# A change to a kernel

A Trainium2 kernel in raw Bass. Each change is traced through the code before it is run; then its result is given, and at the end why.

## The inputs

The reference program's inputs, by name, type and shape:

~~~text
x: float32 [8, 256, 128]
ctx_1024: float32 [8, 256, 128]
g_xattn: float32 [2]
g_ffn: float32 [2]
L0_xattn_igate_w: float32 [8, 384]
L0_xattn_igate_b: float32 [8]
L0_xattn_fgate_w: float32 [8, 384]
L0_xattn_fgate_b: float32 [8]
L0_xattn_ln_scale: float32 [128]
L0_ffn_gate_w: float32 [128, 8]
L0_ffn_w1: float32 [8, 128, 512]
L0_ffn_w3: float32 [8, 128, 512]
L0_ffn_w2: float32 [8, 512, 128]
L1_xattn_Wq: float32 [128, 128]
L1_xattn_bq: float32 [128]
L1_xattn_Wk: float32 [128, 128]
L1_xattn_bk: float32 [128]
L1_xattn_Wv: float32 [128, 128]
L1_xattn_bv: float32 [128]
L1_xattn_We: float32 [8, 128, 128]
L1_xattn_be: float32 [8, 128]
L1_xattn_Wo: float32 [128, 128]
L1_xattn_bo: float32 [128]
L1_ffn_router_weight: float32 [16, 128]
L1_ffn_e_bias: float32 [16]
L1_ffn_gate_w: float32 [16, 64, 128]
L1_ffn_up_w: float32 [16, 64, 128]
L1_ffn_down_w: float32 [16, 128, 64]
L1_ffn_sh_gate_w: float32 [128, 128]
L1_ffn_sh_up_w: float32 [128, 128]
L1_ffn_sh_down_w: float32 [128, 128]
~~~

## The kernel

This version passes the check below. Parts that the changes do not touch are left out, as marked.

~~~python
from contextlib import ExitStack
import concourse.bass as bass
from concourse import mybir
P = 128
B, S, D = 8, 256, 128
T = B * S
NT = T // P
CH = S // P
H0, DH0 = 8, 16
VW = DH0 + 1
BH = B * H0
E0, F0 = 8, 512
FC0 = F0 // P
NBLK = (2 * T + E0 * (P - 1)) // P
NBLK += NBLK % 2
H1, DH1 = 16, 8
HG, HJ = 4, 4
ST = P // HJ
NU = 2 * CH * HG
SM = 3 * DH1
EO = 8
E1, I1, K1 = 16, 64, 4
# ... lines 23 to 25 left out
TT = 512
LN_EPS = 1e-5
NORM_EPS = 1e-6
NEG = -1.0e30
LOWEST = -3.0e38
ALU = mybir.AluOpType
ACT = mybir.ActivationFunctionType
AX = mybir.AxisListType
# ... lines 34 to 37 left out
U32 = mybir.dt.uint32
def layout(widths):
    at, out = 0, {}
    for name, w in widths:
        out[name] = (at, at + w)
        at += w
    return out, at
CONST, NCONST = layout([
    ("ident", P), ("future", P), ("before", P), ("of_seq", B), ("neg_of_head", H0),
    ("of_head", H0), ("quarter_of_head", H0), ("quarter_block", H0 * VW), ("block_start", NT),
    ("not_first", P), ("block_index", NBLK * E0), ("rev8", E0), ("rev16", E1),
    ("query_lo", 1), ("key_lo", 1), ("expert_cols", (FC1 - 1) * P),
])
PARAM, NPARAM = layout([
    ("gwq", 2 * H0), ("gwk", 2 * H0), ("gwv", 2 * H0), ("gate_b", 2), ("ln_scale", D), ("gates", 4),
    ("router0", E0), ("router1", E1), ("e_bias", E1), ("bq", HG), ("bk", HG), ("bv", D),
    ("wv", D), ("wo", D), ("be", EO), ("bo", D),
])
def rd(ap):
    return ap.bitcast(F32R)
class Chain:
    def __init__(self, eng, sem):
        self.eng, self.sem, self.base, self.n, self.turn, self.per = eng, sem, 0, 0, None, 0
    def enter(self, turn, per):
        self.base, self.n, self.turn, self.per = self.base + self.n, 0, turn, per
    def leave(self, turns):
        assert self.n == self.per, (self.n, self.per)
        self.base, self.n, self.turn = self.base + turns * self.per, 0, None
    def value(self):
        return self.base + self.n if self.turn is None else self.turn * self.per + (self.base + self.n)
    def link(self, ins):
        ins.then_inc(self.sem, 1)
        self.n += 1
        self.eng.wait_ge(self.sem, self.value())
def ge(eng, sem, value):
    if not (isinstance(value, int) and value <= 0):
        eng.wait_ge(sem, value)
def pipelined(eng, n, stages, extra=None, peel=0):
    least, most = min(lag for _, lag in stages), max(lag for _, lag in stages)
    first = most + peel
    def turn(k, parity):
        for stage, lag in stages:
            if not isinstance(k, int) or 0 <= k - lag < n + (stage is extra):
                stage(k - lag, (parity - lag) % 2)
    passes = (n + least - first) // 2
    for k in range(least, first):
        turn(k, k % 2)
    with eng.Fori(0, passes) as it:
        for i in range(2):
            turn(it * 2 + (first + i), (first + i) % 2)
    for k in range(first + 2 * passes, n + most):
        turn(k, k % 2)
def turns(eng, n, ahead, behind, peel, turn):
    first = behind + peel
    passes = (n - ahead - first) // 2
    for k in range(-ahead, first):
        turn(k, k % 2)
    with eng.Fori(0, passes) as it:
        for i in range(2):
            turn(it * 2 + (first + i), (first + i) % 2)
    for k in range(first + 2 * passes, n + behind):
        turn(k, k % 2)
def among(b, n):
    return not isinstance(b, int) or 0 <= b < n
def loads(b, i, units):
    return units * (b // 2 + 1) if isinstance(b, int) else (b - i) * (units // 2) + units
def build(nc, a, scr_x, scr_y, out, stage=9):
    es = ExitStack()
    with es:
        def sb(name, shape, dt=F32, stack=es):
            return stack.enter_context(nc.sbuf_tensor(name, shape, dt))
        def sem(name):
            return es.enter_context(nc.semaphore(name))
        ps = [es.enter_context(nc.psum_tensor(f"bank{i}", [P, 512], F32)) for i in range(4)]
        pw = [es.enter_context(nc.psum_tensor(f"wide{i}", [P, 1024], F32)) for i in range(2)]
# ... lines 113 to 115 left out
        xn = sb("xn", [P, NT, D])
# ... lines 117 to 124 left out
        def C(name):
            return con[:, CONST[name][0]:CONST[name][1]]
        def A(name):
            return par[:, PARAM[name][0]:PARAM[name][1]]
        ffn = ExitStack()
        wh = sb("w13h", [P, 2 * E0 * F0], F32, ffn)
        wl = sb("w13l", [P, 2 * E0 * F0], F32, ffn)
        ml = ExitStack()
        wst = [sb(f"wst{i}", [P, F0], F32, ml) for i in range(2)]
        zero = sb("zero", [P, P], F32, ml)
        vaug = sb("vaug", [P, NT, H0 * VW], F32, ml)
        num = sb("num", [P, NT, H0 * VW], F32, ml)
        gwc = sb("gwc", [P, 2 * H0], F32, ml)
        lnsg = sb("lnsg", [P, D], F32, ml)
        ident_bf = sb("ident_bf", [P, P], BF16, ml)
        future_bf = sb("future_bf", [P, 4, P], BF16, ml)
# ... lines 141 to 148 left out
        LS = [sb(f"LS{i}", [P, 3 * P], F32, ml) for i in range(2)]
# ... lines 150 to 158 left out
        mo = ExitStack()
        w2 = sb("w2", [P, E0 * F0], F32, mo)
        rt = sb("rt", [P, 8, NT * E0], F32, mo)
        sm = sb("sm", [P, 8, NT], F32, mo)
        ex = sb("ex", [P, 4, E0], F32, mo)
        cmpb = sb("cmpb", [P, NBLK * E0], F32, mo)
        routed = sb("routed", [P, NT * E0], BF16, mo)
        slot = sb("slot", [P, 2, NT], U32, mo)
        share = sb("share", [P, 2, NT], F32, mo)
        bcol = sb("bcol", [1, 2, NBLK], F32, mo)
        boff = sb("boff", [1, NBLK], I32, mo)
        xg = [sb(f"xg{i}", [P, D], F32, mo) for i in range(2)]
        xgh = [sb(f"xgh{i}", [P, P], F32, mo) for i in range(2)]
        xgl = [sb(f"xgl{i}", [P, P], F32, mo) for i in range(2)]
        sg = [sb(f"sg{i}", [P, F0], F32, mo) for i in range(2)]
        hb = [sb(f"hb{i}", [P, F0], F32, mo) for i in range(2)]
        hT = [sb(f"hT{i}", [P, F0], F32, mo) for i in range(2)]
        yb = [sb(f"yb{i}", [P, D], F32, mo) for i in range(2)]
        gy = [sb(f"gy{i}", [P, NT, D], F32, mo) for i in range(2)]
        mo.close()
        ffn.close()
        at3 = ExitStack()
        Kd = [sb(f"Kd{i}", [P, HG, HJ, S], F32, at3) for i in range(2)]
        Qd = sb("Qd", [P, HG, HJ, S], F32, at3)
        vp = [sb(f"vp{i}", [P, CH, H1, ST], F32, at3) for i in range(2)]
# ... lines 184 to 205 left out
        on = sb("on", [P, CH, D], F32, at3)
# ... lines 207 to 230 left out
        s_v = sem("dve_step")
# ... lines 232 to 235 left out
        s_xn = sem("xn_ready")
# ... lines 237 to 270 left out
        s_clr = sem("scratch_cleared")
# ... lines 272 to 280 left out
        s_sc = sem("tokens_scattered")
        s_xg = [sem(f"block_tokens_{i}_loaded") for i in range(2)]
# ... lines 283 to 287 left out
        s_hb = sem("hidden_ready")
        s_H = sem("hidden_transposed_in_psum")
        s_hT = sem("hidden_transposed_copied")
        s_Y = sem("block_out_in_psum")
        s_yb = sem("block_out_copied")
        s_ys = [sem(f"block_out_{i}_stored") for i in range(2)]
        s_gy = [sem(f"tile_{t}_gathered") for t in range(NT)]
        s_x2 = sem("x2_ready")
        c_w = sem("attention_weights_loaded")
        c_wa = sem("mean_expert_ready")
        c_wp = sem("output_weights_in_psum")
        c_wc = sem("output_weights_ready")
        c_z = sem("attention_zeros_ready")
# ... lines 301 to 350 left out
        def _(sp):
            sp.dma_start(x[:], a["x_nat"].rearrange("p (t d) -> p t d", d=D)).then_inc(s_x, 16)
            sp.dma_start(con[:], a["const"]).then_inc(s_con, 16)
            sp.dma_start(par[:], a["param"]).then_inc(s_par, 16)
            sp.dma_start(ctxT[:], a["ctxT"]).then_inc(s_ctx, 16)
            sp.dma_start(vaug[:], a["vaug"].rearrange("p (t d) -> p t d", d=H0 * VW)).then_inc(s_va, 16)
            sp.wait_ge(s_zero, 1)
            sp.dma_start(scr_x.rearrange("(r p) d -> p r d", p=P),
                         zero[:].unsqueeze(1).broadcast_to([P, NBLK, D])).then_inc(s_clr, 16)
            for b in range(B):
                sp.wait_ge(s_gT, b // 2 + 1)
                for k in range(2):
                    sp.dma_start(g64[b * H0:(b + 1) * H0, k, :],
                                 xn_gates(xn)[k * H0:(k + 1) * H0, b * S:(b + 1) * S]).then_inc(s_g64, 16)
            with sp.Fori(0, B // 2) as it:
                for i in range(2):
                    sp.wait_ge(s_free, it * 2 + (i + 1))
                    sp.dma_start(ctS[i][:], a["ctxT"][:, bass.ds((it * 2 + i) * S, S)]).then_inc(s_ct[i], 16)
                    for u in (2 * i, 2 * i + 1):
                        sp.wait_ge(s_wl, it * 4 + (u + 1))
                        sp.dma_start(wst[u % 2][:], a["w13"][:, bass.ds((it * 4 + u) * F0, F0)])\
                            .then_inc(s_w[u % 2], 16)
            if stage == 1:
                sp.wait_ge(s_x1, 1)
                sp.dma_start(out.rearrange("p (t d) -> p t d", d=D), x[:]).then_inc(s_out, 16)
                sp.wait_ge(s_out, 16)
                sp.wait_ge(s_clr, 16)
                return
            sp.wait_ge(s_x1, 1)
            sp.wait_ge(s_wl, 2 + 2 * E0)
            sp.wait_ge(s_clr, 16)
            sp.dma_start(w2[:], a["w2"]).then_inc(s_w2, 16)
            sp.wait_ge(s_sc, 16 * 2 * NT)
            def load_block(j, i):
                ge(sp, s_T, j - 1)
                sp.dma_start(xg[i][:], scr_x[bass.ds(j * P, P), :]).then_inc(s_xg[i], 16)
            pipelined(sp, NBLK, [(load_block, 0)], peel=2)
            if stage == 2:
                sp.wait_ge(s_x2, NT)
                sp.dma_start(out.rearrange("p (t d) -> p t d", d=D), x[:]).then_inc(s_out, 16)
                sp.wait_ge(s_out, 16)
                return
            sp.wait_ge(s_yb, NBLK)
            for dst, name in ((wqs, "wqs"), (wks, "wks")):
                sp.dma_start(dst[:], a[name]).then_inc(c_w, 16)
            sp.dma_start(we[:], a["we"].rearrange("p (e d) -> p e d", d=D)).then_inc(c_w, 16)
            sp.wait_ge(c_z, 5)
            def place(k, i):
                if among(k + 1, B):
                    ge(sp, c_V, k)
                    sp.dma_start(ctS[1 - i][:], a["ctxT"][:, bass.ds((k + 1) * S, S)]).then_inc(c_ct[1 - i], 16)
                    sp.wait_ge(c_ks, k + 2)
                    for j in range(HJ):
                        rows = slice(j * ST, (j + 1) * ST)
                        sp.dma_start(Kd[1 - i][rows, :, j, :], Kn[rows, :, :]).then_inc(c_kd[1 - i], 16)
                ge(sp, c_P2, k * NU)
                if among(k + 1, B):
                    sp.dma_start(Kst[1 - i][:], Kn[:]).then_inc(c_kst[1 - i], 16)
                if among(k, B):
                    sp.wait_ge(c_q2, k * 2 + 2)
                    for j in range(HJ):
                        rows = slice(j * ST, (j + 1) * ST)
                        sp.dma_start(Qd[rows, :, j, :], Q2[rows, :, :]).then_inc(c_qd, 16)
            turns(sp, B, 1, 0, 2, place)
            sp.wait_ge(s_x3, B)
# ... lines 416 to 427 left out
        def ln_stats(dve, v, src, k, eps=LN_EPS):
            for t in range(NT):
                dve.bn_stats(st[:, t, :], src[:, t, :]).then_inc(v.sem, 1)
            v.n += NT
            dve.wait_ge(v.sem, v.value())
            v.link(dve.tensor_tensor(lnw[:, 0, :], st[:, :, 1], st[:, :, 4], ALU.add))
            v.link(dve.tensor_scalar(lnw[:, 0, :], lnw[:, 0, :], 0.5, None, ALU.mult))
            v.link(dve.tensor_tensor(lnw[:, 1, :], st[:, :, 1], st[:, :, 4], ALU.subtract))
            v.link(dve.tensor_tensor(lnw[:, 1, :], lnw[:, 1, :], lnw[:, 1, :], ALU.mult))
            v.link(dve.tensor_tensor(lnw[:, 2, :], st[:, :, 2], st[:, :, 5], ALU.add))
            v.link(dve.tensor_scalar(lnw[:, 2, :], lnw[:, 2, :], 1.0 / D, eps, ALU.mult, ALU.add))
            dve.scalar_tensor_tensor(out=lnw[:, 3, :], in0=lnw[:, 1, :], scalar=0.25, in1=lnw[:, 2, :],
                                     op0=ALU.mult, op1=ALU.add).then_inc(s_var, 1)
            dve.wait_ge(s_var, k)
            dve.wait_ge(s_pow, k)
            v.link(dve.tensor_tensor(lnw[:, 5, :], lnw[:, 4, :], lnw[:, 4, :], ALU.mult))
            v.link(dve.tensor_tensor(lnw[:, 5, :], lnw[:, 5, :], lnw[:, 3, :], ALU.mult))
            v.link(dve.tensor_scalar(lnw[:, 5, :], lnw[:, 5, :], -0.5, 1.5, ALU.mult, ALU.add))
            v.link(dve.tensor_tensor(lnw[:, 6, :], lnw[:, 5, :], lnw[:, 4, :], ALU.mult))
        def ln_apply(dve, dst, src, sem):
            for t in range(NT):
                dve.tensor_scalar(dst[:, t, :], src[:, t, :], lnw[:, 0, t:t + 1], lnw[:, 6, t:t + 1],
                                  ALU.subtract, ALU.mult).then_inc(sem, 1)
        def ln_power(act, ch, k):
            act.wait_ge(s_var, k)
            ch.link(act.activation(lnw[:, 4, :], lnw[:, 3, :], ACT.Ln))
            act.activation(lnw[:, 4, :], lnw[:, 4, :], ACT.Exp, scale=-0.5).then_inc(s_pow, 1)
        def pick(dve, v, val, eq, sel, top, first, rev, m, n):
            wide = lambda t: t.unsqueeze(2).broadcast_to([P, m, n])
            v.link(dve.tensor_reduce(top, val, AX.X, ALU.max))
            v.link(dve.tensor_tensor(eq, val, wide(top), ALU.is_equal))
            v.link(dve.tensor_tensor(eq, eq, rev.unsqueeze(1).broadcast_to([P, m, n]), ALU.mult))
            v.link(dve.tensor_reduce(first, eq, AX.X, ALU.max))
            v.link(dve.tensor_tensor(sel, eq, wide(first), ALU.is_equal))
            v.link(dve.scalar_tensor_tensor(out=val, in0=sel, scalar=NEG, in1=val, op0=ALU.mult, op1=ALU.add))
        @block.vector
        def _(dve):
            v = Chain(dve, s_v)
            dve.memset(zero[:], 0.0).then_inc(s_zero, 1)
            dve.wait_ge(s_x, 16)
            ln_stats(dve, v, x, 1)
# ... lines 469 to 471 left out
            dve.tensor_copy(ident_bf[:], C("ident")).then_inc(s_bc, 1)
            dve.tensor_copy(future_bf[:], C("future").unsqueeze(1).broadcast_to([P, 4, P])).then_inc(s_bc, 1)
            dve.tensor_copy(rd(dlt[:]), C("of_head").unsqueeze(2).broadcast_to([P, H0, P])).then_inc(s_bc, 1)
            dve.tensor_copy(before_bf[:], C("before")).then_inc(s_bc, 1)
            dve.memset(ones_bf[:], 1.0).then_inc(s_bc, 1)
            dve.memset(ahl[:, 2 * P:], 1.0).then_inc(s_bc, 1)
            dve.tensor_tensor(gwc[:], A("gwk"), A("gwv"), ALU.add).then_inc(s_bc, 1)
            dve.wait_ge(s_tg, 1)
            dve.tensor_scalar(lnsg[:], A("ln_scale"), tg[:, 0:1], None, ALU.mult).then_inc(s_bc, 1)
            dve.wait_ge(s_bc, 8)
            for i in range(4):
                dve.wait_ge(s_tr, i + 1)
                dve.tensor_copy(xT[:, bass.ts(i, 512)], ps[i][:]).then_inc(s_xT, 1)
            IG, FG, AZ, EZ, L, LF, CS, AA, MM, ONE = range(10)
            g = lambda i: g64[:, i, :]
            dve.memset(g(ONE), 1.0).then_inc(s_v, 1)
            v.n += 1
            dve.wait_ge(s_g64, 16 * 2 * B)
# ... lines 490 to 505 left out
            dve.tensor_tensor(rd(Rm[:]), mhl[:].unsqueeze(1).broadcast_to([P, H0, S]),
                              C("neg_of_head").unsqueeze(2).broadcast_to([P, H0, S]), ALU.mult).then_inc(s_bc, 1)
            dve.wait_ge(s_wps, 4)
            dve.tensor_copy(wT[:], ps[0][:, 0:4 * BH].rearrange("p (c r) -> p c r", r=BH)).then_inc(s_wT, 1)
# ... lines 510 to 512 left out
            def prepare(it, i):
                b = it * 2 + i
                dve.wait_ge(s_free, it * 2 + (i + 1))
                dve.tensor_scalar(rd(LS[i][:]), ahl[:], con[:, bass.ds(CONST["of_seq"][0] + b, 1)], None,
                                  ALU.mult).then_inc(s_ls, 1)
                dve.tensor_tensor(Ks[i][:].rearrange("p (h d) -> p h d", d=DH0),
                                  vh(vaug[:, b * CH, :])[:, :, 0:DH0],
                                  wT[:, 0, bass.ds(b * H0, H0)].unsqueeze(2).broadcast_to([P, H0, DH0]),
                                  ALU.mult).then_inc(s_ks, 1)
            with dve.Fori(0, B // 2) as it:
                for i in range(2):
                    prepare(it, i)
                for u in range(4):
# ... lines 526 to 531 left out
                    if c == 0:
                        dve.wait_ge(s_st, it * 2 + (i + 1))
                        dve.tensor_tensor(stm[:], ps[1][:, 0:H0 * VW], C("quarter_block"), ALU.mult).then_inc(s_stm, 1)
                        dve.wait_ge(s_PV, it * 4 + (u + 3))
                        dve.tensor_copy(num[:, b * CH, :], ps[0][:, 0:H0 * VW]).then_inc(s_num, 1)
                    else:
                        dve.wait_ge(s_I, it * 2 + (i + 1))
# ... lines 539 to 542 left out
                        dve.wait_ge(s_PV, it * 4 + (u + 3))
                        dve.tensor_tensor(num[:, b * CH + 1, :], tmp[:], ps[0][:, 0:H0 * VW], ALU.add).then_inc(s_num, 1)
            dve.wait_ge(s_num, NT)
            n4 = num[:].rearrange("p t (h w) -> p (t h) w", w=VW)
# ... lines 547 to 556 left out
            v.n += NT
            dve.wait_ge(s_v, v.value())
            v.link(dve.tensor_tensor(xn[:], xn[:], lnsg[:].unsqueeze(1).broadcast_to([P, NT, D]), ALU.mult))
            dve.tensor_tensor(x[:], x[:], xn[:], ALU.add).then_inc(s_x1, 1)
            dve.wait_ge(s_x1, 1)
            if stage == 1:
                return
            dve.wait_ge(s_wl, 2 + 2 * E0)
            dve.wait_ge(s_clr, 16)
            ln_stats(dve, v, x, 3)
            ln_apply(dve, xn, x, s_xn)
            te = lambda t: t.rearrange("p (t e) -> p t e", e=E0)
            tile1 = lambda t: t.unsqueeze(2).broadcast_to([P, NT, E0])
            pr, eq, s1, s2, tc, inc, pos, one = (rt[:, i, :] for i in range(8))
            dve.memset(one, 1.0).then_inc(s_v, 1)
            v.n += 1
            dve.wait_ge(s_lg, 1)
            lg = pw[0][:, 0:NT * E0]
            v.link(dve.tensor_reduce(sm[:, 0, :], te(lg), AX.X, ALU.max))
            dve.tensor_tensor(te(pr), te(lg), tile1(sm[:, 0, :]), ALU.subtract).then_inc(s_lx, 1)
            dve.wait_ge(s_ex, 1)
            v.link(dve.tensor_reduce(sm[:, 0, :], te(eq), AX.X, ALU.add))
# ... lines 579 to 581 left out
            pick(dve, v, te(pr), te(eq), te(s2), sm[:, 3, :], sm[:, 4, :], C("rev8"), NT, E0)
            dve.tensor_tensor(routed[:], s1, s2, ALU.add).then_inc(s_ro, 1)
            v.link(dve.tensor_tensor(sm[:, 4, :], sm[:, 2, :], sm[:, 3, :], ALU.add))
            v.link(dve.reciprocal(sm[:, 5, :], sm[:, 4, :]))
            v.link(dve.tensor_scalar(sm[:, 5, :], sm[:, 5, :], tg[:, 1:2], None, ALU.mult))
            for k in range(2):
                v.link(dve.tensor_tensor(share[:, k, :], sm[:, 2 + k, :], sm[:, 5, :], ALU.mult))
            et = lambda t: t.rearrange("p (e t) -> p e t", t=NT)
            dve.wait_ge(s_rk, 1)
            v.link(dve.tensor_copy(et(tc), ps[0][:, P:2 * P].rearrange("p (t e) -> p e t", e=E0)))
            v.link(dve.tensor_tensor_scan(inc, C("not_first"), tc, 0.0, ALU.mult, ALU.add))
            v.link(dve.tensor_tensor(et(pos), et(inc)[:, :, NT - 1].unsqueeze(2).broadcast_to([P, E0, NT]),
                                     C("block_start").unsqueeze(1).broadcast_to([P, E0, NT]), ALU.is_gt))
# ... lines 595 to 601 left out
            for k, s in enumerate((s1, s2)):
                v.link(dve.tensor_tensor(eq, s, pos, ALU.mult))
                v.link(dve.tensor_reduce(sm[:, 6 + k, :], te(eq), AX.X, ALU.add))
                dve.tensor_copy(slot[:, k, :], sm[:, 6 + k, :]).then_inc(s_sl, 1)
            b3 = lambda t: t.rearrange("p (j e) -> p j e", e=E0)
            v.link(dve.tensor_tensor(b3(cmpb[0:1, :]), b3(C("block_index")[0:1, :]),
# ... lines 608 to 611 left out
            def split_tokens(j, i):
                dve.wait_ge(s_T, j + 1)
                ge(dve, s_U, j - 1)
                dve.tensor_copy(rd(xgh[i][:]), ps[0][:, 0:P]).then_inc(s_xp, 1)
                dve.wait_ge(s_xp, j * 2 + 1)
                dve.tensor_tensor(rd(xgl[i][:]), ps[0][:, 0:P], xgh[i][:], ALU.subtract).then_inc(s_xp, 1)
            def hidden(j, i):
                dve.wait_ge(s_U, j + 1)
                dve.wait_ge(s_sg, j + 1)
                ge(dve, s_H, j - 1)
                dve.tensor_tensor(hb[i][:], sg[i][:], pw[1][:, i * F0:(i + 1) * F0], ALU.mult).then_inc(s_hb, 1)
            def block_out(j, i):
                dve.wait_ge(s_Y, j + 1)
                if isinstance(j, int):
                    ge(dve, s_ys[i], 16 * (j // 2))
                else:
                    dve.wait_ge(s_ys[i], (j - i) * 8)
                dve.tensor_copy(yb[i][:], ps[3][:, 0:P]).then_inc(s_yb, 1)
            pipelined(dve, NBLK, [(split_tokens, -1), (hidden, 0), (block_out, 2)], peel=2)
            def prepare_attention():
                for i in range(2):
                    dve.memset(Kd[i][:], 0.0).then_inc(c_z, 1)
                    dve.memset(vp[i][:], 0.0).then_inc(c_z, 1)
                dve.memset(Qd[:], 0.0).then_inc(c_z, 1)
                dve.memset(mp[:], 0.0).then_inc(c_z, 1)
                dve.wait_ge(c_z, 6)
                for i in range(2):
                    dve.memset(vp[i][:, :, :, DH1:DH1 + 1], 1.0).then_inc(c_z, 1)
                dve.wait_ge(c_z, 8)
                v.link(dve.tensor_scalar(bqs[:], A("bq"), float(DH1) ** -0.5, None, ALU.mult))
                dve.wait_ge(c_w, 48)
                v.link(dve.tensor_reduce(wem[:], we[:].rearrange("p e d -> p d e"), AX.X, ALU.add))
                v.link(dve.tensor_scalar(wem[:], wem[:], tg[:, 2:3], 1.0 / EO, ALU.mult, ALU.mult))
                v.link(dve.tensor_reduce(bem[:], A("be"), AX.X, ALU.add))
                v.link(dve.tensor_scalar(bem[:], bem[:], tg[:, 2:3], 1.0 / EO, ALU.mult, ALU.mult))
                dve.tensor_copy(bemb[:], bem[:, 0:1].broadcast_to([P, P])).then_inc(c_wa, 1)
                dve.wait_ge(c_wp, 1)
                dve.tensor_copy(wc[:], ps[0][:, 0:P]).then_inc(c_wc, 1)
                dve.scalar_tensor_tensor(out=cb[:], in0=A("bo"), scalar=tg[:, 2:3], in1=ps[0][:, P:2 * P],
                                         op0=ALU.mult, op1=ALU.add).then_inc(c_wc, 1)
                dve.wait_ge(c_wc, 2)
            if stage > 2:
                prepare_attention()
            for t in range(NT):
                dve.wait_ge(s_gy[t], 32)
                dve.scalar_tensor_tensor(out=xn[:, t, :], in0=gy[0][:, t, :], scalar=share[:, 0, t:t + 1],
                                         in1=x[:, t, :], op0=ALU.mult, op1=ALU.add).then_inc(s_v, 1)
                v.n += 1
                dve.wait_ge(s_v, v.value())
                dve.scalar_tensor_tensor(out=x[:, t, :], in0=gy[1][:, t, :], scalar=share[:, 1, t:t + 1],
                                         in1=xn[:, t, :], op0=ALU.mult, op1=ALU.add).then_inc(s_x2, 1)
            dve.wait_ge(s_x2, NT)
            if stage == 2:
                return
            ln_stats(dve, v, x, 4)
            ln_apply(dve, xn, x, s_xn)
            dve.wait_ge(s_xn, 3 * NT)
            v.link(dve.tensor_tensor(x[:], x[:], cb[:].unsqueeze(1).broadcast_to([P, NT, D]), ALU.add))
            def take_max(b, n):
                c, g, half = n // 8, n // 2 % 4, n % 2
                dve.wait_ge(c_P1, b * NU + (n + 1))
                h = g * HJ + half * 2
                dve.tensor_reduce(mx[:, c, h:h + 2], pw[0][:, half * 512:(half + 1) * 512]
                                  .rearrange("p (j t) -> p j t", t=S), AX.X, ALU.max).then_inc(c_R, 1)
            def split_max(b):
                dve.wait_ge(c_R, b * NU + NU)
                ge(dve, c_MT, b)
                col = lambda k: mp[:].rearrange("p c g (j r) -> p c (g j) r", r=ST)[:, :, :, SM + k]
                dve.tensor_scalar(rd(col(0)), mx[:], -1.0, None, ALU.mult).then_inc(c_mp, 1)
                dve.wait_ge(c_mp, b * 2 + 1)
                dve.scalar_tensor_tensor(out=rd(col(1)), in0=mx[:], scalar=-1.0, in1=col(0),
                                         op0=ALU.mult, op1=ALU.subtract).then_inc(c_mp, 1)
            def add_values(b, i):
                dve.wait_ge(c_V, b + 1)
                ge(dve, c_PV, (b - 1) * HG)
                dve.tensor_tensor(vp[i][:, :, :, 0:DH1],
                                  ps[0][:, 0:CH * D].rearrange("p (c h d) -> p c h d", h=H1, d=DH1),
                                  A("bv").rearrange("p (h d) -> p h d", d=DH1).unsqueeze(1).broadcast_to([P, CH, H1, DH1]),
                                  ALU.add).then_inc(c_vp, 1)
            def add_max(b, i):
                dve.wait_ge(c_MT, b + 1)
                dve.wait_ge(c_qs, b + 1)
                ge(dve, c_qd, b * 64)
                for k in range(2):
                    dve.tensor_tensor(rd(Q2[:, 2 * k:2 * k + 2, :]), Qs[i][:, 2 * k:2 * k + 2, :],
                                      ps[k][:].rearrange("p (g s) -> p g s", s=S), ALU.add).then_inc(c_q2, 1)
            def normalize(b, i):
                dve.wait_ge(c_OT, b + 1)
                for c in range(CH):
                    o = ps[2 + c][:].rearrange("p (h r) -> p h r", r=ST)
                    dve.reciprocal(rec[:, c, :], o[:, :, DH1]).then_inc(c_rec, 1)
                dve.wait_ge(c_rec, b * 2 + 2)
                ge(dve, c_nT, b)
                for c in range(CH):
                    o = ps[2 + c][:].rearrange("p (h r) -> p h r", r=ST)
                    dve.tensor_tensor(on[:, c, :].rearrange("p (h d) -> p h d", d=DH1), o[:, :, 0:DH1],
                                      rec[:, c, :].unsqueeze(2).broadcast_to([P, H1, DH1]), ALU.mult).then_inc(c_on, 1)
            def residual3(b, i):
                dve.wait_ge(c_Y, b + 1)
                dve.tensor_tensor(x[:, bass.ds(b * CH, CH), :], x[:, bass.ds(b * CH, CH), :],
                                  ps[3][:, 0:CH * D].rearrange("p (c d) -> p c d", d=D), ALU.add).then_inc(s_x3, 1)
# ... lines 713 to 733 left out
            for i in range(4):
                at = slice(i * 512, (i + 1) * 512)
                dve.wait_ge(s_xT, 13 + i)
                v.link(dve.tensor_copy(rd(xTh[:, at]), xT[:, at]))
                dve.tensor_tensor(rd(xTl[:, at]), xT[:, at], xTh[:, at], ALU.subtract).then_inc(d_xT, 1)
            SC, SB, MK, EQ, SEL, ACC = (r1[:, i, :] for i in range(6))
            te = lambda t: t.rearrange("p (t e) -> p t e", e=E1)
# ... lines 741 to 745 left out
            W = [r4[:, i, :] for i in range(12)]
# ... lines 747 to 800 left out
        def _(act):
# ... lines 802 to 805 left out
            for i in range(4):
                act.wait_ge(s_gps, i + 1)
                bank = (pw[0][:, 0:512], pw[0][:, 512:1024], pw[1][:, 0:512], pw[1][:, 512:1024])[i]
                act.activation(xn_gates(xn)[:, i * 512:(i + 1) * 512], bank[0:2 * H0, :], ACT.Copy).then_inc(s_gT, 1)
            IG, FG, AZ, EZ, L, LF, CS, AA, MM, ONE = range(10)
            g = lambda i: g64[:, i, :]
# ... lines 812 to 835 left out
            ln_power(act, ch, 3)
            for i in range(4):
                act.wait_ge(s_tr, 5 + i)
                act.activation(xT[:, i * 512:(i + 1) * 512], ps[i][:], ACT.Copy).then_inc(s_xT, 1)
            act.wait_ge(s_lx, 1)
            act.activation(rt[:, 1, :], rt[:, 0, :], ACT.Exp).then_inc(s_ex, 1)
            def silu(j, i):
                act.wait_ge(s_G, j + 1)
                ge(act, s_hb, j - 1)
                act.activation(sg[i][:], pw[0][:, i * F0:(i + 1) * F0], ACT.Silu).then_inc(s_sg, 1)
            def copy_hidden(j, i):
                act.wait_ge(s_H, j + 1)
                ge(act, s_Y, j - 1)
                act.activation(hT[i][:], ps[1 + i][:], ACT.Copy).then_inc(s_hT, 1)
            pipelined(act, NBLK, [(silu, 0), (copy_hidden, 1)], peel=2)
            if stage == 2:
                return
            ln_power(act, ch, 4)
            for i in range(4):
                act.wait_ge(s_tr, 9 + i)
                act.activation(xT[:, i * 512:(i + 1) * 512], ps[i][:], ACT.Copy).then_inc(s_xT, 1)
            def exponentials(b, n):
                g, c, half = n // 4, n // 2 % 2, n % 2
                act.wait_ge(c_P2, b * NU + (n + 1))
                if n % 4 == 0:
                    ge(act, c_PV, b * HG + (g - 1))
                act.activation(et3[g % 2][c][:, 2 * half:2 * half + 2, :],
                               pw[1][:, half * 512:(half + 1) * 512].rearrange("p (j s) -> p j s", s=S), ACT.Exp)\
                    .then_inc(c_X, 1)
            def copy_sums(b, k):
                act.wait_ge(c_PV, b * HG + (2 * k + 2))
                if k == 0:
                    ge(act, c_OT, b)
                act.activation(o32[:, 2 * k:2 * k + 2, :], ps[2 + k][:].rearrange("p (g s) -> p g s", s=S), ACT.Copy)\
                    .then_inc(c_O, 1)
            def copy_keys(b):
                act.wait_ge(c_K, b + 1)
                ge(act, c_ks, b)
                for g in range(HG):
                    act.activation(k32[:, g, :], ps[g // 2][:, g % 2 * S:(g % 2 + 1) * S], ACT.Identity,
                                   bias=A("bk")[:, g:g + 1]).then_inc(c_k32, 1)
                act.wait_ge(c_k32, b * HG + HG)
                act.activation(rd(khi[:]), k32[:], ACT.Copy, scale=C("key_lo")).then_inc(c_khi, 1)
            def copy_queries(b):
                act.wait_ge(c_Q, b + 1)
                ge(act, c_qs, b)
                for g in range(HG):
                    act.activation(q32[:, g, :], ps[g // 2][:, g % 2 * S:(g % 2 + 1) * S], ACT.Identity,
                                   bias=bqs[:, g:g + 1], scale=float(DH1) ** -0.5).then_inc(c_q32, 1)
                act.wait_ge(c_q32, b * HG + HG)
                act.activation(rd(qhi[:]), q32[:], ACT.Copy, scale=C("query_lo")).then_inc(c_qhi, 1)
            def copy_turned(b):
                act.wait_ge(c_nT, b + 1)
                ge(act, c_Y, b)
                act.activation(onT[:], ps[2][:, 0:CH * P].rearrange("p (c s) -> p c s", s=P), ACT.Copy)\
                    .then_inc(c_nc, 1)
# ... lines 892 to 911 left out
            for i in range(4):
                act.wait_ge(s_tr, 13 + i)
                act.activation(xT[:, i * 512:(i + 1) * 512], ps[i][:], ACT.Copy).then_inc(s_xT, 1)
            act.wait_ge(d_w, 32)
            for k in range(2):
                at = slice(k * FC1 * P, (k + 1) * FC1 * P)
                act.activation(rd(guh[:, at]), graw[:, at], ACT.Copy).then_inc(d_wh, 1)
            act.wait_ge(d_lg, 1)
            act.activation(r1[:, 0, :], pw[0][:, 0:NT * E1], ACT.Exp, scale=-1.0).then_inc(d_sg, 1)
# ... lines 921 to 926 left out
        def _(pool):
# ... lines 928 to 932 left out
            with pool.Fori(0, B // 2) as it:
                for i in range(2):
# ... lines 935 to 939 left out
                    for u in (2 * i, 2 * i + 1):
                        pool.wait_ge(s_wh, it * 4 + (u + 1))
                        at = bass.ds((it * 4 + u) * F0, F0)
                        pool.tensor_tensor(rd(wl[:, at]), wst[u % 2][:], wh[:, at], ALU.subtract).then_inc(s_wl, 1)
            if stage == 1:
                return
            pool.wait_ge(s_clr, 16)
            pool.wait_ge(s_xn, 2 * NT)
            for k in range(2):
                pool.wait_ge(s_sl, k + 1)
                for t in range(NT):
                    pool.indirect_dma_start(out=scr_x, out_offset=bass.IndirectOffsetOnAxis(slot[:, k, t:t + 1], axis=0),
                                            in_=xn[:, t, :], in_offset=None).then_inc(s_sc, 16)
            def store_block(j, i):
                pool.wait_ge(s_yb, j + 1)
                pool.dma_start(scr_y[bass.ds(j * P, P), :], yb[i][:]).then_inc(s_ys[i], 16)
            pipelined(pool, NBLK, [(store_block, 0)])
            for i in range(2):
                pool.wait_ge(s_ys[i], 16 * (NBLK // 2))
            for t in range(NT):
                for k in range(2):
                    pool.indirect_dma_start(out=gy[k][:, t, :], out_offset=None, in_=scr_y,
                                            in_offset=bass.IndirectOffsetOnAxis(slot[:, k, t:t + 1], axis=0))\
                        .then_inc(s_gy[t], 16)
            if stage == 2:
                return
            def split(k, i):
                if not among(k + 1, B):
                    return
                pool.wait_ge(c_khi, k + 2)
                if among(k, B):
                    pool.wait_ge(c_kd[i], loads(k, i, 64))
                    pool.wait_ge(c_kst[i], loads(k, i, 16))
                pool.tensor_tensor(rd(Kn[:]), k32[:], khi[:], ALU.subtract).then_inc(c_ks, 1)
                pool.wait_ge(c_qhi, k + 2)
                ge(pool, c_q2, k * 2)
                pool.tensor_tensor(rd(Qs[1 - i][:]), q32[:], qhi[:], ALU.subtract).then_inc(c_qs, 1)
# ... lines 977 to 982 left out
            for k in range(2):
                at = slice(k * FC1 * P, (k + 1) * FC1 * P)
                pool.wait_ge(d_wh, k + 1)
                pool.tensor_tensor(rd(gul[:, at]), graw[:, at], guh[:, at], ALU.subtract).then_inc(d_wl, 1)
        @block.tensor
        def _(pe):
            def turn_xn(use):
                for i in range(4):
                    pe.wait_ge(s_xn, use * NT + 4 * (i + 1))
                    for k in range(4):
                        ins = pe.transpose(ps[i][:, k * P:(k + 1) * P], xn[:, 4 * i + k, :], C("ident"))
                    ins.then_inc(s_tr, 1)
# ... lines 995 to 1075 left out
            def tokens(j, i):
                ge(pe, s_xp, j * 2)
                if isinstance(j, int):
                    pe.wait_ge(s_xg[i], 16 * (j // 2 + 1))
                else:
                    pe.wait_ge(s_xg[i], (j - i) * 8 + 16)
                pe.transpose(ps[0][:, 0:P], xg[i][:], C("ident")).then_inc(s_T, 1)
            def up(j, i):
                at = pe.value_load(boff[0:1, bass.ds(j, 1)], min_val=0, max_val=(E0 - 1) * F0)
                pe.wait_ge(s_xp, j * 2 + 2)
                for bank, m, free, ready in ((pw[0], 0, s_sg, s_G), (pw[1], 1, s_hb, s_U)):
                    o = bank[:, i * F0:(i + 1) * F0]
                    ge(pe, free, j - 1)
                    hi, lo = (w[:, bass.ds(at + m * E0 * F0, F0)] for w in (wh, wl))
                    pe.matmul(o, rd(xgh[i][:]), rd(hi), start=True, stop=False)
                    pe.matmul(o, rd(xgh[i][:]), rd(lo), start=False, stop=False)
                    pe.matmul(o, rd(xgl[i][:]), rd(hi), start=False, stop=True).then_inc(ready, 1)
            def turn_hidden(j, i):
                pe.wait_ge(s_hb, j + 1)
                ge(pe, s_hT, j - 1)
                for c in range(FC0):
                    ins = pe.transpose(ps[1 + i][:, c * P:(c + 1) * P], hb[i][:, c * P:(c + 1) * P], C("ident"))
                ins.then_inc(s_H, 1)
            def down(j, i):
                at = pe.value_load(boff[0:1, bass.ds(j, 1)], min_val=0, max_val=(E0 - 1) * F0)
                pe.wait_ge(s_hT, j + 1)
                ge(pe, s_yb, j)
                for c in range(FC0):
                    ins = pe.matmul(ps[3][:, 0:P], hT[i][:, c * P:(c + 1) * P], w2[:, bass.ds(at + c * D, D)],
                                    start=(c == 0), stop=(c == FC0 - 1))
                ins.then_inc(s_Y, 1)
# ... lines 1107 to 1116 left out
            def scores_for_max(b, i, n):
                c, g, half = n // 8, n // 2 % 4, n % 2
                if n == 0:
                    pe.wait_ge(c_qs, b + 1)
                    pe.wait_ge(c_kd[i], loads(b, i, 64))
                ge(pe, c_R, b * NU + (n - 1) if n else (b - 1) * NU + (NU - 1))
                pe.matmul(pw[0][:, half * 512:(half + 1) * 512], rd(Qs[i][:, g, c * P:(c + 1) * P]),
                          rd(Kd[i][:, g, 2 * half:2 * half + 2, :]), start=True, stop=True).then_inc(c_P1, 1)
            def scores_less_max(b, i, n):
                g, c, half = n // 4, n // 2 % 2, n % 2
                if n == 0:
                    pe.wait_ge(c_qd, b * 64 + 64)
                    pe.wait_ge(c_kst[i], loads(b, i, 16))
                ge(pe, c_X, b * NU + (n - 1) if n else (b - 1) * NU + (NU - 1))
                pe.matmul(pw[1][:, half * 512:(half + 1) * 512], rd(Kst[i][:, g, c * P:(c + 1) * P]),
                          rd(Qd[:, g, 2 * half:2 * half + 2, :]), start=True, stop=True).then_inc(c_P2, 1)
# ... lines 1133 to 1145 left out
            def keys(b):
                ge(pe, c_q2, (b - 1) * 2)
                for g in range(HG):
                    ins = pe.matmul(ps[g // 2][:, g % 2 * S:(g % 2 + 1) * S], wks[:, g * P:(g + 1) * P],
                                    ctxT[:, bass.ds(b * S, S)], start=True, stop=True)
                ins.then_inc(c_K, 1)
            def queries(b):
                pe.wait_ge(c_k32, b * HG + HG)
                for g in range(HG):
                    ins = pe.matmul(ps[g // 2][:, g % 2 * S:(g % 2 + 1) * S], wqs[:, g * P:(g + 1) * P],
                                    xT[:, bass.ds(b * S, S)], start=True, stop=True)
                ins.then_inc(c_Q, 1)
            def values(b, i):
                pe.wait_ge(c_ct[i], loads(b, i, 16))
                pe.wait_ge(c_q32, min(b + 2, B) * HG if isinstance(b, int) else b * HG + 2 * HG)
                for c in range(CH):
                    ins = pe.matmul(ps[0][:, c * D:(c + 1) * D], ctS[i][:, c * P:(c + 1) * P], A("wv"),
                                    start=True, stop=True)
                ins.then_inc(c_V, 1)
            def max_rows(b):
                pe.wait_ge(c_mp, b * 2 + 2)
                pe.wait_ge(c_vp, b + 1)
                for g in range(HG):
                    for c in range(CH):
                        at = g % 2 * S + c * P
                        ins = pe.transpose(ps[g // 2][:, at:at + P], mp[:, c, g, :], C("ident"))
                ins.then_inc(c_MT, 1)
            def turn_sums(b):
                pe.wait_ge(c_O, b * 2 + 2)
                for c in range(CH):
                    for g in range(HG):
                        ins = pe.transpose(ps[2 + c][:, g * P:(g + 1) * P], o32[:, g, c * P:(c + 1) * P], C("ident"))
                ins.then_inc(c_OT, 1)
            def turn_attention(b):
                pe.wait_ge(c_on, b * 2 + 2)
                for c in range(CH):
                    ins = pe.transpose(ps[2][:, c * P:(c + 1) * P], on[:, c, :], C("ident"))
                ins.then_inc(c_nT, 1)
            def attention_out(b):
                pe.wait_ge(c_nc, b + 1)
                for c in range(CH):
                    ins = pe.matmul(ps[3][:, c * D:(c + 1) * D], onT[:, c, :], wc[:], start=True, stop=True)
                ins.then_inc(c_Y, 1)
# ... lines 1189 to 1249 left out
            def down2(it, k):
                pe.wait_ge(d_h1, it * (2 * FC1) + (k * FC1 + FC1 + 2))
                pe.wait_ge(d_h, it * (2 * (FC1 - 1)) + ((k + 1) * (FC1 - 1) + 2))
                for q in range(TT // P):
                    for c in range(FC1):
                        ins = pe.matmul(ps[2 + k][:, q * D:(q + 1) * D], hT1[k][:, c, q * P:(q + 1) * P], dn[:, c, :],
                                        start=(c == 0), stop=(c == FC1 - 1))
                ins.then_inc(d_Y, 1)
            with pe.Fori(0, T // TT // 2) as it:
# ... lines 1259 to 1264 left out
                down2(it, 1)
def xn_gates(xn):
    return xn[0:2 * H0, :, :].rearrange("p t d -> p (t d)")
def kernel(**inputs):
# ... lines 1269 to 1271 left out
    nc = bacc.Bacc("TRN2", target_bir_lowering=False, num_devices=1)
    arrays = lay_out(np, {k: np.asarray(v) for k, v in inputs.items()})
    aps = {}
    for name, arr in arrays.items():
        aps[name] = nc.dram_tensor("in_" + name, arr.shape, mybir.dt.from_np(arr.dtype), kind="ExternalInput").ap()
    out = nc.dram_tensor("out", (P, NT * D), F32, kind="ExternalOutput").ap()
    scr_x = nc.dram_tensor("scratch_x", (NBLK * P, D), F32).ap()
    scr_y = nc.dram_tensor("scratch_y", (NBLK * P, D), F32).ap()
    build(nc, aps, scr_x, scr_y, out)
    r = run(nc, [{"in_" + n: t for n, t in arrays.items()}], core_ids=[0])
    got = r.results[0]["out"]
    return np.ascontiguousarray(got.reshape(P, NT, D).transpose(1, 0, 2).reshape(B, S, D))
def lay_out(np, v):
    f = np.float32
    def tiles(t):
        return t.reshape(NT, P, D).transpose(1, 0, 2)
# ... lines 1288 to 1296 left out
    c["of_seq"][:] = (r[:, None] % BH) // H0 == np.arange(B)
    c["of_head"][:] = r[:, None] % H0 == np.arange(H0)
    c["neg_of_head"][:] = -1.0 * (r[:, None] % H0 == np.arange(H0))
    c["quarter_of_head"][:] = 0.25 * (r[:, None] // DH0 == np.arange(H0))
    c["quarter_block"][:] = np.repeat(0.25 * (r[:, None] // DH0 == np.arange(H0)), VW, 1)
    c["block_start"][:] = P * np.arange(NT)
    c["not_first"][:] = np.arange(P) % NT != 0
    c["block_index"][:] = np.repeat(np.arange(NBLK), E0)
    c["rev8"][:] = E0 - np.arange(E0)
    c["rev16"][:] = E1 - np.arange(E1)
    c["query_lo"][:, 0] = 1.0 * (r % ST // DH1 == 2)
    c["key_lo"][:, 0] = 1.0 * (r % ST // DH1 == 1)
    for e in range(E1):
        for row in (e, E1 + e):
# ... lines 1311 to 1317 left out
    q["gate_b"][:BH, 0] = np.tile(v["L0_xattn_igate_b"], B)
    q["gate_b"][:BH, 1] = np.tile(v["L0_xattn_fgate_b"], B)
# ... lines 1320 to 1326 left out
    for w, wt, bias in ((wqs, "L1_xattn_Wq", "bq"), (wks, "L1_xattn_Wk", "bk")):
# ... lines 1328 to 1359 left out
~~~

## The check

Each version is built for the chip and then run in the instruction-level simulator with its race detector on. The run must end, and the outputs must be finite and agree with the reference within bounds. A version can fail by a data race, a semaphore race, a deadlock, NaN or inf, wrong values, a read of memory that it has not written, or a refusal by the build. The simulator fills memory that was never written with NaN and refuses most reads of bytes that still belong to an earlier tile.

## Change 1, to the kernel above

~~~diff
--- before.py
+++ after.py
@@ -44,7 +44,7 @@
     return out, at
 CONST, NCONST = layout([
     ("ident", P), ("future", P), ("before", P), ("of_seq", B), ("neg_of_head", H0),
-    ("of_head", H0), ("quarter_of_head", H0), ("quarter_block", H0 * VW), ("block_start", NT),
+    ("of_head", H0), ("quarter_of_head", H0), ("quarter_block", H0 * VW), ("block_start", NT), ("result_row", NT),
     ("not_first", P), ("block_index", NBLK * E0), ("rev8", E0), ("rev16", E1),
     ("query_lo", 1), ("key_lo", 1), ("expert_cols", (FC1 - 1) * P),
 ])
@@ -131,7 +131,7 @@
         wl = sb("w13l", [P, 2 * E0 * F0], F32, ffn)
         ml = ExitStack()
         wst = [sb(f"wst{i}", [P, F0], F32, ml) for i in range(2)]
-        zero = sb("zero", [P, P], F32, ml)
+        zero = sb("zero", [P, D + 2], F32, ml)
         vaug = sb("vaug", [P, NT, H0 * VW], F32, ml)
         num = sb("num", [P, NT, H0 * VW], F32, ml)
         gwc = sb("gwc", [P, 2 * H0], F32, ml)
@@ -164,7 +164,6 @@
         cmpb = sb("cmpb", [P, NBLK * E0], F32, mo)
         routed = sb("routed", [P, NT * E0], BF16, mo)
         slot = sb("slot", [P, 2, NT], U32, mo)
-        share = sb("share", [P, 2, NT], F32, mo)
         bcol = sb("bcol", [1, 2, NBLK], F32, mo)
         boff = sb("boff", [1, NBLK], I32, mo)
         xg = [sb(f"xg{i}", [P, D], F32, mo) for i in range(2)]
@@ -174,7 +173,9 @@
         hb = [sb(f"hb{i}", [P, F0], F32, mo) for i in range(2)]
         hT = [sb(f"hT{i}", [P, F0], F32, mo) for i in range(2)]
         yb = [sb(f"yb{i}", [P, D], F32, mo) for i in range(2)]
-        gy = [sb(f"gy{i}", [P, NT, D], F32, mo) for i in range(2)]
+        xa = [sb(f"xa{i}", [P, NT, D + 2], F32, mo) for i in range(2)]
+        dw = sb("dw", [P, NBLK, 2], F32, mo)
+        rw = [sb(f"rw{i}", [P, 2], F32, mo) for i in range(2)]
         mo.close()
         ffn.close()
         at3 = ExitStack()
@@ -291,7 +292,10 @@
         s_Y = sem("block_out_in_psum")
         s_yb = sem("block_out_copied")
         s_ys = [sem(f"block_out_{i}_stored") for i in range(2)]
-        s_gy = [sem(f"tile_{t}_gathered") for t in range(NT)]
+        s_xa = sem("tokens_copied")
+        s_dw = sem("slot_rows_and_weights_loaded")
+        s_rw = sem("block_rows_and_weights_ready")
+        s_y2 = [sem(f"results_{t}_loaded") for t in range(4)]
         s_x2 = sem("x2_ready")
         c_w = sem("attention_weights_loaded")
         c_wa = sem("mean_expert_ready")
@@ -356,7 +360,7 @@
             sp.dma_start(vaug[:], a["vaug"].rearrange("p (t d) -> p t d", d=H0 * VW)).then_inc(s_va, 16)
             sp.wait_ge(s_zero, 1)
             sp.dma_start(scr_x.rearrange("(r p) d -> p r d", p=P),
-                         zero[:].unsqueeze(1).broadcast_to([P, NBLK, D])).then_inc(s_clr, 16)
+                         zero[:].unsqueeze(1).broadcast_to([P, NBLK, D + 2])).then_inc(s_clr, 16)
             for b in range(B):
                 sp.wait_ge(s_gT, b // 2 + 1)
                 for k in range(2):
@@ -381,12 +385,20 @@
             sp.wait_ge(s_clr, 16)
             sp.dma_start(w2[:], a["w2"]).then_inc(s_w2, 16)
             sp.wait_ge(s_sc, 16 * 2 * NT)
+            sp.dma_start(dw[:], scr_x[:, D:D + 2].rearrange("(j p) w -> p j w", p=P)).then_inc(s_dw, 16)
             def load_block(j, i):
                 ge(sp, s_T, j - 1)
-                sp.dma_start(xg[i][:], scr_x[bass.ds(j * P, P), :]).then_inc(s_xg[i], 16)
+                sp.dma_start(xg[i][:], scr_x[bass.ds(j * P, P), 0:D]).then_inc(s_xg[i], 16)
             pipelined(sp, NBLK, [(load_block, 0)], peel=2)
+            for i in range(2):
+                sp.wait_ge(s_ys[i], 16 * (NBLK // 2))
+            for q in range(4):
+                for k in range(2):
+                    at = slice(1 + k * T + q * 4 * P, 1 + k * T + (q + 1) * 4 * P)
+                    sp.dma_start(xa[k][:, 4 * q:4 * q + 4, 0:D], scr_y[at, :].rearrange("(t p) d -> p t d", p=P))\
+                        .then_inc(s_y2[q], 16)
             if stage == 2:
-                sp.wait_ge(s_x2, NT)
+                sp.wait_ge(s_x2, 4)
                 sp.dma_start(out.rearrange("p (t d) -> p t d", d=D), x[:]).then_inc(s_out, 16)
                 sp.wait_ge(s_out, 16)
                 return
@@ -585,7 +597,8 @@
             v.link(dve.reciprocal(sm[:, 5, :], sm[:, 4, :]))
             v.link(dve.tensor_scalar(sm[:, 5, :], sm[:, 5, :], tg[:, 1:2], None, ALU.mult))
             for k in range(2):
-                v.link(dve.tensor_tensor(share[:, k, :], sm[:, 2 + k, :], sm[:, 5, :], ALU.mult))
+                v.link(dve.tensor_tensor(xa[k][:, :, D + 1], sm[:, 2 + k, :], sm[:, 5, :], ALU.mult))
+                v.link(dve.tensor_scalar(xa[k][:, :, D].bitcast(U32), C("result_row"), float(k * T), None, ALU.add))
             et = lambda t: t.rearrange("p (e t) -> p e t", t=NT)
             dve.wait_ge(s_rk, 1)
             v.link(dve.tensor_copy(et(tc), ps[0][:, P:2 * P].rearrange("p (t e) -> p e t", e=E0)))
@@ -626,7 +639,10 @@
                     ge(dve, s_ys[i], 16 * (j // 2))
                 else:
                     dve.wait_ge(s_ys[i], (j - i) * 8)
-                dve.tensor_copy(yb[i][:], ps[3][:, 0:P]).then_inc(s_yb, 1)
+                dve.tensor_copy(rw[i][:], dw[:, bass.ds(j, 1), :]).then_inc(s_rw, 1)
+                dve.wait_ge(s_rw, j + 1)
+                dve.tensor_scalar(yb[i][:], ps[3][:, 0:P], rw[i][:, 1:2], None, ALU.mult).then_inc(s_yb, 1)
+            dve.wait_ge(s_dw, 16)
             pipelined(dve, NBLK, [(split_tokens, -1), (hidden, 0), (block_out, 2)], peel=2)
             def prepare_attention():
                 for i in range(2):
@@ -652,15 +668,12 @@
                 dve.wait_ge(c_wc, 2)
             if stage > 2:
                 prepare_attention()
-            for t in range(NT):
-                dve.wait_ge(s_gy[t], 32)
-                dve.scalar_tensor_tensor(out=xn[:, t, :], in0=gy[0][:, t, :], scalar=share[:, 0, t:t + 1],
-                                         in1=x[:, t, :], op0=ALU.mult, op1=ALU.add).then_inc(s_v, 1)
-                v.n += 1
-                dve.wait_ge(s_v, v.value())
-                dve.scalar_tensor_tensor(out=x[:, t, :], in0=gy[1][:, t, :], scalar=share[:, 1, t:t + 1],
-                                         in1=xn[:, t, :], op0=ALU.mult, op1=ALU.add).then_inc(s_x2, 1)
-            dve.wait_ge(s_x2, NT)
+            for q in range(4):
+                t4 = slice(4 * q, 4 * q + 4)
+                dve.wait_ge(s_y2[q], 32)
+                v.link(dve.tensor_tensor(x[:, t4, :], x[:, t4, :], xa[0][:, t4, 0:D], ALU.add))
+                dve.tensor_tensor(x[:, t4, :], x[:, t4, :], xa[1][:, t4, 0:D], ALU.add).then_inc(s_x2, 1)
+            dve.wait_ge(s_x2, 4)
             if stage == 2:
                 return
             ln_stats(dve, v, x, 4)
@@ -839,6 +852,9 @@
                 act.activation(xT[:, i * 512:(i + 1) * 512], ps[i][:], ACT.Copy).then_inc(s_xT, 1)
             act.wait_ge(s_lx, 1)
             act.activation(rt[:, 1, :], rt[:, 0, :], ACT.Exp).then_inc(s_ex, 1)
+            act.wait_ge(s_xn, 2 * NT)
+            for k in range(2):
+                act.activation(xa[k][:, :, 0:D], xn[:], ACT.Copy).then_inc(s_xa, 1)
             def silu(j, i):
                 act.wait_ge(s_G, j + 1)
                 ge(act, s_hb, j - 1)
@@ -944,23 +960,18 @@
             if stage == 1:
                 return
             pool.wait_ge(s_clr, 16)
-            pool.wait_ge(s_xn, 2 * NT)
             for k in range(2):
                 pool.wait_ge(s_sl, k + 1)
+                pool.wait_ge(s_xa, k + 1)
                 for t in range(NT):
                     pool.indirect_dma_start(out=scr_x, out_offset=bass.IndirectOffsetOnAxis(slot[:, k, t:t + 1], axis=0),
-                                            in_=xn[:, t, :], in_offset=None).then_inc(s_sc, 16)
+                                            in_=xa[k][:, t, :], in_offset=None).then_inc(s_sc, 16)
             def store_block(j, i):
                 pool.wait_ge(s_yb, j + 1)
-                pool.dma_start(scr_y[bass.ds(j * P, P), :], yb[i][:]).then_inc(s_ys[i], 16)
+                pool.wait_ge(s_dw, 16)
+                pool.indirect_dma_start(out=scr_y, out_offset=bass.IndirectOffsetOnAxis(rw[i][:, 0:1].bitcast(U32), axis=0),
+                                        in_=yb[i][:], in_offset=None, bounds_check=2 * T - 1, oob_is_err=False).then_inc(s_ys[i], 16)
             pipelined(pool, NBLK, [(store_block, 0)])
-            for i in range(2):
-                pool.wait_ge(s_ys[i], 16 * (NBLK // 2))
-            for t in range(NT):
-                for k in range(2):
-                    pool.indirect_dma_start(out=gy[k][:, t, :], out_offset=None, in_=scr_y,
-                                            in_offset=bass.IndirectOffsetOnAxis(slot[:, k, t:t + 1], axis=0))\
-                        .then_inc(s_gy[t], 16)
             if stage == 2:
                 return
             def split(k, i):
@@ -1275,8 +1286,8 @@
     for name, arr in arrays.items():
         aps[name] = nc.dram_tensor("in_" + name, arr.shape, mybir.dt.from_np(arr.dtype), kind="ExternalInput").ap()
     out = nc.dram_tensor("out", (P, NT * D), F32, kind="ExternalOutput").ap()
-    scr_x = nc.dram_tensor("scratch_x", (NBLK * P, D), F32).ap()
-    scr_y = nc.dram_tensor("scratch_y", (NBLK * P, D), F32).ap()
+    scr_x = nc.dram_tensor("scratch_x", (NBLK * P, D + 2), F32).ap()
+    scr_y = nc.dram_tensor("scratch_y", (1 + 2 * T, D), F32).ap()
     build(nc, aps, scr_x, scr_y, out)
     r = run(nc, [{"in_" + n: t for n, t in arrays.items()}], core_ids=[0])
     got = r.results[0]["out"]
@@ -1300,6 +1311,7 @@
     c["quarter_of_head"][:] = 0.25 * (r[:, None] // DH0 == np.arange(H0))
     c["quarter_block"][:] = np.repeat(0.25 * (r[:, None] // DH0 == np.arange(H0)), VW, 1)
     c["block_start"][:] = P * np.arange(NT)
+    c["result_row"][:] = 1 + P * np.arange(NT) + r[:, None]
     c["not_first"][:] = np.arange(P) % NT != 0
     c["block_index"][:] = np.repeat(np.arange(NBLK), E0)
     c["rev8"][:] = E0 - np.arange(E0)
~~~

### Trace

1. The hunks, in order.
- CONST gains `result_row` (NT columns). `zero` becomes [P, D+2]. `share` goes.
- `gy` (2 x 16 x 128 fp32) becomes `xa` (2 x 16 x 130), plus `dw` [P,40,2] and `rw` (2 x [P,2]).
- `s_gy` goes; `s_xa`, `s_dw`, `s_rw` and `s_y2[4]` come.
- sp: the clear is 130 wide, `dw` is loaded, `xg` takes columns 0:D, results load as plain DMAs, and the `s_x2` wait is 4.
- dve: weight and row number go to columns D+1 and D of `xa`. `block_out` scales by `rw`. The x2 sums run in quarters.
- act: copies `xn` into both `xa`.
- pool: scatters from `xa`, `store_block` becomes an indirect scatter with a bounds check, and the gathers go.
- DRAM: `scr_x` is 130 wide, `scr_y` has 1+2T rows. lay_out fills `result_row`.

2. Space. `gy` was 16384 B and `xa` is 16640 B. `dw` adds 320 and `rw` adds 16, while `share` removes 128: +464 B. CONST adds 64 and `zero` 8. The growth is small and the total cannot be formed from the printed lines.

3. Filling `xa`. Column D+1 and column D are written by `v.link` instructions, before `slot` is copied with `s_sl`. ACT writes 0:D after `act.wait_ge(s_xn, 2 * NT)`. Pool waits `s_sl` k+1 and `s_xa` k+1, so all 130 columns exist before each scatter. The removed pool wait on `s_xn` is covered, because `s_xa` implies it.
Do earlier tenants of these bytes still get read? `num`, `vaug` and `LS` feed work finished before `s_x1`; `wst` ends with `s_wl`, and `zero` is read by the clear, covered by `s_clr`. The definitions of `before_bf` and `ones_bf` are left out, so their overlap is not decided here.

4. Clearing and `dw`. `zero[:]` is memset whole at 130 columns, and the clear writes 40 x 128 rows of 130, which is all of `scr_x`. The `dw` load comes after `sp.wait_ge(s_sc, 16 * 2 * NT)`, so all 32 scatters have landed; the Trainium skill treats the full count as data landed. Unused slots hold row 0 and weight 0.0. NBLK = (4096 + 1016)//128 = 39, made 40.

5. Does an integer row survive the trip? `xa[k][:, :, D].bitcast(U32)` converts the float sum to an integer. `tensor_copy(rw[i][:], dw[...])` then passes it as fp32, a subnormal pattern. The Trainium skill's account of integer adds on raw subnormal patterns speaks against flushing, though that passage covers raw-bit mode. A copy without arithmetic gives no reason to lose the bits. This stays a small risk.

6. Reuse of `rw` and `yb`. Block 0: `ge(s_ys[0], 0)` is skipped, `rw[0]` is written, `s_rw` >= 1, and `yb[0]` is scaled. Block 2 waits `s_ys[0]` >= 16, so store 0 has finished reading both. Block 20 in the loop waits (20-0)*8 = 160, ten stores. Block 39 waits 16*19 = 304 on `s_ys[1]`, the stores of blocks 1 to 37. `s_rw` has one incrementing engine and a wait for each value. No premature overwrite arises.

7. Deadlock? dve waits `s_dw` before its pipeline. `s_dw` needs `s_sc`, which needs pool, which needs `s_sl` (already issued by dve) and `s_xa` (act, before silu). act needs `s_xn`, issued earlier by dve. sp blocks in `load_block` on `s_T`, whose own stage on PE waits for `xg` and `s_xp`. After the loads sp waits `s_ys` 320 on each parity: 20 stores each. Nothing closes into a cycle.

8. Row numbers against the bound. `c["result_row"][:] = 1 + P * np.arange(NT) + r[:, None]`, with r the partition number, as the token layout `reshape(NT, P, D)` requires.
- k=0: token 0 gets row 1; token 2047 (t=15, r=127) gets 1 + 1920 + 127 = 2048.
- k=1: 2048 is added, so token 0 gets 2049, token 1000 gets 3049, and token 2047 gets 4096.
`scr_y` has 1 + 4096 = 4097 rows, so row 4096 is inside the tensor. The scatter, however, carries `bounds_check=2 * T - 1, oob_is_err=False`, which is 4095. Does index 4096 pass? Read as the largest permitted index, 4095 rejects 4096; read as an exclusive limit, it rejects 4095 as well. Under both readings the second result of token 2047 is skipped silently, since `oob_is_err=False` raises nothing.

9. Who reads that row? For q=3, k=1 the slice is 1 + 2048 + 1536 = 3585 up to 4097, so it includes row 4096. It lands at `xa[1][127, 15, 0:D]`. No other instruction writes `scr_y`: there is no clear of it, and pad rows go to row 0. The load therefore reads 128 floats that nothing wrote, and the simulator fills such memory with NaN.
dve's `x[:, t4, :] + xa[1][:, t4, 0:D]` needs that row at partition 127, tile 15.

10. Row 0. Every pad slot of every block writes row 0, so one DMA names it many times, and the blocks of opposite parity are not ordered: store 38 does not wait for store 39 or the reverse. The Trainium skill warns that a repeated scatter index keeps one writer's data. Here no line reads row 0: the loads start at row 1. All pads also write `0.0` times a finite result. The values are harmless, but two unordered DMAs can write the same bytes. Whether the detector resolves runtime rows is not visible: the passing scatters into `scr_x` also run unordered, but on distinct slots. This keeps a race as the second possibility.

11. Result loads and sums. `s_y2[q]` receives two increments of 16 and is waited at 32. Quarter q covers tokens 512q to 512q+511, matching `(t p) d -> p t d`. The two adds are ordered by `v.link`, and `s_x2` reaches 4. `xa` is overwritten after the scatters ended (`s_sc`).

12. Weighing. Step 9 is certain on every schedule: token 2047's second result row is skipped and then loaded unwritten. Step 10 is possible and depends on the detector's granularity. A refusal of the read itself would be the memory form of the same fault. The forecast is a failure by NaN, from the bound being one too small.

Verdict before the run: it produces NaN or inf (chance of passing: 5 in 100).

### Result

The version failed with a data race.

~~~text
RaceCondition: Single-core race (core 0)
WRITE(scratch_y) without proper synchronization with prior op WRITE(scratch_y) that updates block_out_0_stored to 288, but this WRITE only waited on block_out_0_stored >= 272. Both are SDMA packets (numbered per (queue, engine) ring, over the whole run, in the order their producers registered them): prior is packets on SWDGE queue 0 (qPoolDynamic) engines 0,1,2,3,4,5,6,7,8,9,10,11,12,13,14,15 (#66 on engine 0); current is packets on SWDGE queue 0 (qPoolDynamic) engines 0,1,2,3,4,5,6,7,8,9,10,11,12,13,14,15 (#67 on engine 0): the two DMAs spray these bytes over their engines differently (or the [cut]
Prior Instruction I-2857 :  PL DMACopy out=[dt.float32@scratch_y_set:[[128, 4097], [1, 128]]] in=[dt.float32@yb0_set:[[128, 128], [1, 128]], dt.uint32@rw0_set:[[2, 128], [1, 1]], R[Pool_val_4095_2855]] queue=qPoolDynamic mode=Copy oob_is_err=False cce_op=AluOpType.bypass single_packet=False ant_dge_precooked=False  update:S[block_out_0_stored]+=16
Current Instruction I-2864 :  PL DMACopy out=[dt.float32@scratch_y_set:[[128, 4097], [1, 128]]] in=[dt.float32@yb1_set:[[128, 128], [1, 128]], dt.uint32@rw1_set:[[2, 128], [1, 1]], R[Pool_val_4095_2862]] queue=qPoolDynamic mode=Copy oob_is_err=False cce_op=AluOpType.bypass single_packet=False ant_dge_precooked=False  update:S[block_out_1_stored]+=16
~~~

## Trying a fix

Step 10 found it: prior I-2857 stores block 34 (16*18 = 288), current I-2864 block 35, knowing only 272; both write pad row 0. Each store must wait for the one before. Step 8's bound 4095 also skips row 4096 and is mended. The message is cut.

~~~diff
--- before.py
+++ after.py
@@ -970,7 +970,8 @@
                 pool.wait_ge(s_yb, j + 1)
                 pool.wait_ge(s_dw, 16)
+                ge(pool, s_ys[1 - i], (j + i) * 8)
                 pool.indirect_dma_start(out=scr_y, out_offset=bass.IndirectOffsetOnAxis(rw[i][:, 0:1].bitcast(U32), axis=0),
-                                        in_=yb[i][:], in_offset=None, bounds_check=2 * T - 1, oob_is_err=False).then_inc(s_ys[i], 16)
-            pipelined(pool, NBLK, [(store_block, 0)])
+                                        in_=yb[i][:], in_offset=None, bounds_check=2 * T, oob_is_err=False).then_inc(s_ys[i], 16)
+            pipelined(pool, NBLK, [(store_block, 0)], peel=2)
             if stage == 2:
                 return
~~~

Block 35 now waits (35+1)*8 = 288 on block_out_0_stored, block 34 waits 272 on the other semaphore, and block 0 skips its wait. The stores form one chain, and 2 + 2*19 turns still make 40. The bound 4096 admits the last row if it is inclusive. Remaining risks are repeated row 0 inside one DMA, and left-out tiles of the attention stage that overlap xa, dw or rw. Chance of passing: 77 in 100.

The patched version passed the check.

The run confirms that the chained stores and the bound `2 * T` pass together, and that the bound admits row 4096; whether 4095 would have failed is not proven. It was not run on a chip. "Each store must wait for the one before" is too strong: only stores that both hold padding share row 0. The patch orders more than needed and gives up overlapping stores. By the code, separate padding rows for adjacent blocks would also do.

## Why change 1 failed

The rule is that of two DMAs which may write the same bytes, with no drain between them, the later needs a wait that covers the earlier one's full count. Sharing a queue does not order their writes; the Trainium skill says so. Before the change, `store_block` wrote `scr_y[bass.ds(j * P, P), :]`, rows of its own for every block, so the stores needed no order among themselves.

On a chip this race alone would do no harm by the code: the result loads start at row 1 and the padding writes are zeros.

The trace in hindsight. Step 10 had the kind of pair right (stores of adjacent blocks; it named 38 and 39, the report names 34 and 35) but ranked it too low, on a true remark that does not settle the check and on a doubt that could be narrowed: "The values are harmless" and "Whether the detector resolves runtime rows is not visible". The same step held part of the answer: the unordered scatters into `scr_x` pass on distinct slots, so the checker either separates rows at run time or leaves scatters out; the report, which first names 34 and 35, shows that it separates rows. The step's "the blocks of opposite parity are not ordered" is also too wide: through `s_yb` and the wait on `s_ys` in `block_out`, store j knows that every store up to j-2 has ended, so only adjacent blocks are unordered. Harmless values do not excuse two unordered writes from the check.

Step 12 then put the NaN first. The loads of `scr_y` wait for all 320 counts on both `s_ys`, so every store, and the race, comes before them.

The skipped row of steps 8 and 9 was never run by itself, because the patched version mends the bound together with the order. Its pass does show that a bound of 4096 lets index 4096 through, which fits the reading as the largest permitted index. Under that reading 4095 rejects it, as step 8 says.

Step 5's worry about subnormal row numbers did not show up in the simulator: with flushed rows the patched version could not have delivered right values.

To carry over. When a scatter sends all its padding rows to one dump row, check whether waits or an explicit drain order every two of its DMAs that both hold padding; if not, the checker here reports a write race even when nobody reads that row.
